# A change to a kernel

A Trainium2 kernel in raw Bass. Each change is traced through the code before it is run; then its result is given, and at the end why.

## The inputs

From the reference program:

~~~python
kernel_name = 'mk_conv_seq_d2_conv_nchw96_r4_8a7427'
~~~

The reference program's inputs, by name, type and shape:

~~~text
x: float32 [32, 24, 56, 56]
L0_conv_conv_w: float32 [24, 1, 7, 7]
L0_conv_conv_b: float32 [24]
L0_conv_ln_g: float32 [24]
L0_conv_ln_b: float32 [24]
L0_conv_w1: float32 [24, 96]
L0_conv_b1: float32 [96]
L0_conv_w2: float32 [96, 24]
L0_conv_b2: float32 [24]
L0_conv_layer_scale: float32 [24, 1, 1]
L1_conv_fc1_w: float32 [24, 24]
L1_conv_fc1_b: float32 [24]
L1_conv_fc1_s: float32 [24]
L1_conv_fc1_t: float32 [24]
L1_conv_ew: float32 [48, 48]
L1_conv_eb: float32 [48]
L1_conv_es: float32 [48]
L1_conv_et: float32 [48]
L1_conv_fc2_w: float32 [24, 48]
L1_conv_fc2_b: float32 [24]
L1_conv_fc2_s: float32 [24]
L1_conv_fc2_t: float32 [24]
~~~

## The kernel

This version passes the check below. Parts that the changes do not touch are left out, as marked.

~~~python
import concourse.bass as bass
import concourse.mybir as mybir
from contextlib import ExitStack
B, C, HW = 32, 24, 56
F = 4 * C
O = 2 * C
KS = 7
PAD = KS // 2
WS = 8
NN = WS * WS
NB = 8
IMG = HW * HW
CHAN = C * IMG
G = 4
Q = B // (2 * G)
SR = WS
L = SR * HW
NS = HW // SR
NI = Q * NS
NSTEP = 2 * NI
WX = HW // WS
NBLK = 4
LB = L // NBLK
NU = NI * WX
GR = 64 + O
W2 = HW // 2
NSH = (KS + 1) // 2
NCB = 4
ICH = B // 2
KC = 64 + HW
ZL = 2 * HW - 1
NEG = -16384.0
NY = 3
COLS = {}
_at = 0
for _name, _n in (("center", 128), ("mean4", G), ("norm4", G), ("ident", 128), ("negi", NN), ("row_j", 1),
                  ("keep", 1), ("one", 1),
                  ("w1", F), ("w2", 32), ("ls_row", 32), ("ln_g", 1), ("ln_b", 1), ("b1", 1), ("b2", 1), ("ls", 1),
                  ("conv_b", C),
                  ("fc1", 128), ("s1", 1), ("b1f", 1), ("t1", 1),
# ... lines 41 to 44 left out
NCOL = _at
def build(nc, x, zfilt, params, out):
    F32, BF, U16 = mybir.dt.float32, mybir.dt.bfloat16, mybir.dt.uint16
    ALU, ACT = mybir.AluOpType, mybir.ActivationFunctionType
    ctx = ExitStack()
    with ctx:
        def sb(name, shape, dt=F32):
            return ctx.enter_context(nc.sbuf_tensor(name, shape, dt))
        def sem(name):
            return ctx.enter_context(nc.semaphore(name))
        def at_least(eng, s, count):
            if isinstance(count, int) and count <= 0:
                return
            eng.wait_ge(s, count)
        conv_d = nc.dram_tensor("conv_d", (C, 2, HW, B, W2), F32, kind="Internal").ap()
        x1_d = nc.dram_tensor("x1_d", (NI, G, 2 * C, L), F32, kind="Internal").ap()
        idx_d = nc.dram_tensor("idx_d", (2 * WX, 128, G * NB), U16, kind="Internal").ap()
        par = sb("par", [128, NCOL])
        def P(name):
            a, n = COLS[name]
            return par[:, a:a + n]
# ... lines 66 to 69 left out
        NBUF = 4
        NH = 4
# ... lines 72 to 86 left out
        b2s = sb("b2s", [128, 1])
        mhalf = sb("mhalf", [128, WX * G])
        c1 = sb("c1", [128, 1])
        wp = sb("wp", [128, 2, 2, O])
        wq = sb("wq", [128, O])
        ws = sb("ws", [128, O])
        f2 = sb("f2", [128, 64])
        c2 = sb("c2", [128, 1])
        identb = sb("identb", [128, 128], BF)
        nidentb = sb("nidentb", [128, 128], BF)
        negb = sb("negb", [128, 2, NN], BF)
        x1t = ht[:, :, :].rearrange("p (b u) l -> p b u l", b=2)
        x1r = xt[:, :, :].rearrange("p (b u) l -> p b u l", b=2)
        outs = x1o[:, :, :].rearrange("p (b u) l -> p b u l", b=2)
        yb = sb("yb", [128, NY, WX, 2, NN])
        xa = sb("xa", [128, 2, WX, 2, NN])
        rnt = sb("rnt", [128, WX, 2, NN])
        xs = sb("xs", [128, 2, WX, 2, NN])
        sq2 = sb("sq2", [128, 2 * L])
# ... lines 106 to 110 left out
        idx = sb("idx", [128, 2, G, NB], U16)
        idxb = sb("idxb", [128, 2, NN, G, NB], U16)
        onehot = sb("onehot", [128, 2, NN, G, NB], BF)
        pb = sb("pb", [128, 2, 3, G, O], BF)
        gel = sb("gel", [GR, 2, G, NN, NB])
        top = sb("top", [GR, 2, G, NN])
        og = sb("og", [GR, 2, G, WX, NN])
        bank = ctx.enter_context(nc.psum_tensor("bank", [128, 8, 512], F32))
        par_in, zeroed, mhalf_set = sem("par_in"), sem("zeroed"), sem("mhalf_set")
        ready, lnb_dot, edge_set = sem("ready"), sem("lnb_dot"), sem("edge_set")
# ... lines 121 to 139 left out
        x1r_in = [sem(f"x1r_in{i}") for i in range(2)]
        final_out = [sem(f"final_out{i}") for i in range(2)]
        idx_out = sem("idx_out")
        half_mm = sem("half_mm")
        idx_in = [sem(f"idx_in{i}") for i in range(2)]
        CL = ICH * W2
        EARLY = (0, 2)
        EB = (0, 1, 5, 6)
        DB = 2
        MA, MB = 7, 4
        ORDER = (0, 3, 2, 1)
        def window(r, a):
            return 2 * a if r == 0 else 3 - 2 * a
        block = ctx.enter_context(nc.Block())
        @block.sync
        def _(sp):
# ... lines 156 to 164 left out
            def store_channel(c, b):
                sp.wait_ge(conv_evac_a, c + 1)
                sp.wait_ge(conv_evac_v, c + 1)
                for p in range(2):
                    sp.dma_start(conv_d[c, p, :, :, :].rearrange("h b v -> h (b v)"), cvo[b][64 * p:64 * p + HW, :]
                                 ).then_inc(conv_out[b], 16)
# ... lines 171 to 201 left out
            def store_x1(i, b):
                sp.wait_ge(x1_dn, 2 * (i + 1))
                for g in range(G):
                    sp.dma_start(x1_d[i, g, :, :].rearrange("(u c) l -> c u l", u=2),
                                 x1o[32 * g:32 * g + C, 2 * b:2 * b + 2, :]).then_inc(x1_out[b], 16)
# ... lines 207 to 220 left out
            def load_iter(i, b):
                at_least(sp, s["fc1_mm"], 2 * (i - 1))
                for g in range(G):
                    sp.dma_start(x1t[32 * g:32 * g + C, b, :, :],
                                 x1_d[i, g, :, :].rearrange("(u c) l -> c u l", u=2)).then_inc(x1t_in[b], 16)
            def load_res(i, b):
                at_least(sp, s["fin_done"], 2 * (i - 1))
                for p in range(2):
                    sp.dma_start(x1r[64 * p:64 * p + 2 * C, b, :, :], x1_d[i, p:G:2, :, :].rearrange("a c l -> c a l")
                                 ).then_inc(x1r_in[b], 16)
            def store_iter(i, b):
                q, st = i // NS, i % NS
                sp.wait_ge(s["fin_done"], 2 * (i + 1))
                for p in range(2):
                    for u in range(2):
# ... lines 236 to 238 left out
            def pass_idx(m, r):
                k = r % 2
                sp.wait_ge(s["idx_done"], G * (m + 1))
                sp.dma_start(idx_d[r % (2 * WX), :, :], idx[:, k, :, :].rearrange("p s k -> p (s k)")
                             ).then_inc(idx_out, 16)
                sp.wait_ge(idx_out, 16 * (m + 1))
                for h in range(2):
                    half = idx_d[r % (2 * WX), NN * h:NN * h + NN, :]
                    spread = bass.AP(tensor=half.tensor, offset=half.offset, ap=[[0, NN], [1, NN * G * NB]])
                    sp.dma_start(idxb[NN * h:NN * h + NN, k, :, :, :].rearrange("p i s k -> p (i s k)"), spread
                                 ).then_inc(idx_in[k], 16)
# ... lines 250 to 276 left out
        def _(pool):
            for b in range(NCB):
                nc.gpsimd.memset(xrow[b][:, :, :], 0.0).then_inc(conv_zeroed, 1)
            nc.gpsimd.memset(mhalf[:, :], -0.5).then_inc(mhalf_set, 1)
            nc.gpsimd.memset(rse[:, :, :, :, :], 0.0)
            nc.gpsimd.memset(rne[:, :, :, :], 1.0)
            for t in (ht, xt):
                last = nc.gpsimd.memset(t[:, :, :], 0.0)
            last.then_inc(zeroed, 1)
            pool.wait_ge(mhalf_set, 1)
            def inv_std(m):
                pool.wait_ge(ve_d, m + 1)
                at_least(pool, rse_d, m)
                nc.gpsimd.tensor_tensor(rs[:, :], ve[:, :], mhalf[0:LB, 0:NBLK * G], ALU.pow).then_inc(pow_d, 1)
            inv_std(0)
            with pool.Fori(1, NSTEP) as m:
                inv_std(m)
            def inv_norm(i):
                pool.wait_ge(s["nv_done"], i + 1)
                at_least(pool, s["rne_done"], i)
                nc.gpsimd.tensor_tensor(rn[:, :], nv[:, :], mhalf[:, :], ALU.pow).then_inc(s["rn_done"], 1)
            def scale_y(i, k):
                lo, hi = ((0, 4), (4, WX))[k]
                pool.wait_ge(s["rnt_done"], 2 * i + (k + 1))
                b, y = i % 2, i % NY
                nc.gpsimd.tensor_tensor(xa[:, b, lo:hi, :, :].rearrange("p w u i -> p (w u i)"),
                                        rnt[:, lo:hi, :, :].rearrange("p w u i -> p (w u i)"),
                                        yb[:, y, lo:hi, :, :].rearrange("p w u i -> p (w u i)"), ALU.mult
                                        ).then_inc(s["xa_done"], 1)
            for i in range(NI):
                inv_norm(i)
                for k in range(2):
                    scale_y(i, k)
        @block.scalar
        def _(act):
            act.wait_ge(par_in, 16)
            def conv_leave(j, b):
                act.wait_ge(conv_mm, NCB * j + (b + 1))
                at_least(act, conv_out[b], 32 * j)
                nc.scalar.activation(cvo[b][:, 0:CL], bank[0:KC, 2 * b, 0:CL], ACT.Identity,
                                     bias=P("conv_b")[0:KC, bass.ds(NCB * j + b, 1)], scale=1.0
                                     ).then_inc(conv_evac_a, 1)
# ... lines 319 to 323 left out
            def square(m, r):
                act.wait_ge(ctr_d, m + 1)
                nc.scalar.activation(sq[:, :], bank[:, 0, 0:L], ACT.Square).then_inc(sq_d, 1)
                at_least(act, hn_d, m - NBUF + 1)
                nc.scalar.copy(hcs[:, r % NBUF, :], bank[:, 0, 0:L]).then_inc(hcs_d, 1)
            def gelu(m, r):
                at_least(act, mm2_d, m - 1)
                for g in range(G):
                    act.wait_ge(mm1_d, G * m + (g + 1))
                    nc.scalar.activation(gl[:, r % 2, g, :], bank[0:F, 3 + g, 0:L], ACT.Gelu, bias=b1s[:, 0:1],
                                         scale=1.0).then_inc(gelu_d, 1)
# ... lines 335 to 345 left out
            def make_y(i, u, where):
                act.wait_ge(s["fc1_mm"], 2 * i + (u + 1))
                nc.scalar.activation(yb[:, i % NY, :, u, :], bank[:, where, 0:L].rearrange("p (w i) -> p w i", w=WX),
                                     ACT.Identity, bias=c1[:, 0:1],
                                     scale=P("s1")).then_inc(s["y_done"], 1)
            def square_y(i):
                act.wait_ge(s["y_done"], 2 * (i + 1))
                nc.scalar.activation(sq2[:, :], yb[:, i % NY, :, :, :].rearrange("p w u i -> p (w u i)"), ACT.Square
                                     ).then_inc(s["ysq_done"], 1)
            def take_norm(i, k, where):
                lo, hi = ((0, 4), (4, WX))[k]
                act.wait_ge(s["rn_mm"], 2 * i + (k + 1))
                nc.scalar.copy(rnt[:, lo:hi, :, :].rearrange("p w u i -> p (w u i)"),
                               bank[:, where, 0:(hi - lo) * 2 * NN]).then_inc(s["rnt_done"], 1)
            def stationary(i, k):
                lo, hi = ((0, 4), (4, WX))[k]
                b = i % 2
                act.wait_ge(s["xa_done"], 2 * i + (k + 1))
                nc.scalar.activation(xs[:, b, lo:hi, :, :].rearrange("p w u i -> p (w u i)"),
                                     xa[:, b, lo:hi, :, :].rearrange("p w u i -> p (w u i)"), ACT.Identity,
                                     bias=P("one"), scale=P("keep")).then_inc(s["xs_done"], 1)
            def self_gelu(i, x):
                act.wait_ge(s["self_mm"], G * i + (x + 1))
                nc.scalar.activation(og[:, i % 2, x, :, :].rearrange("p w i -> p (w i)"),
                                     bank[0:GR, MB if x == 0 else MA, 0:L], ACT.Gelu).then_inc(s["selfg_done"], 1)
            def split(n, k, part, waits, done):
                act.wait_ge(waits, n + 1)
                nc.scalar.copy(pb[:, k, part, :, :].rearrange("p g o -> p (g o)"), bank[:, 3, 0:G * O]
                               ).then_inc(done, 1)
            def edge_gelu(n, k, t):
                act.wait_ge(s["gat_mm"], G * n + (t + 1))
                if t == 0:
                    at_least(act, s["top_done"], n - 1)
                x = ORDER[t]
                nc.scalar.activation(gel[:, k, x, :, :].rearrange("p i k -> p (i k)"), bank[0:GR, EB[x], :], ACT.Gelu
                                     ).then_inc(s["gel_done"], 1)
            def act_slot(n):
                i, wx = divmod(n, WX)
                k = n % 2
                gather, ahead1 = n >= 0, -1 <= n < NU - 1
                if ahead1:
                    split(n + 1, 1 - k, 0, s["p_mm"], s["hi_done"])
                if gather:
                    edge_gelu(n, k, 0)
                    edge_gelu(n, k, 1)
                if ahead1:
                    split(n + 1, 1 - k, 1, s["res1_mm"], s["mid_done"])
                if gather:
                    edge_gelu(n, k, 2)
                    edge_gelu(n, k, 3)
                if ahead1:
                    split(n + 1, 1 - k, 2, s["res2_mm"], s["lo_done"])
                if wx == 0:
                    self_gelu(i, 3)
                    if i + 2 < NI:
                        make_y(i + 2, 0, MB)
                if wx == 3 and i + 2 < NI:
                    make_y(i + 2, 1, MA)
                if wx == 4 and i + 2 < NI:
                    square_y(i + 2)
                if i + 1 < NI:
                    if wx == 1:
                        take_norm(i + 1, 0, MA)
                    if wx == 2:
                        take_norm(i + 1, 1, MA)
                        stationary(i + 1, 0)
                    if wx == 4:
                        self_gelu(i + 1, 0)
                    if wx == 5:
                        self_gelu(i + 1, 1)
                        stationary(i + 1, 1)
                    if wx == 6:
                        self_gelu(i + 1, 2)
            for m in range(NSTEP - NBUF, NSTEP):
                if m + 3 < NSTEP:
                    square(m + 3, m + 3)
# ... lines 422 to 426 left out
            for k in range(2):
                take_norm(0, k, EARLY[k])
            stationary(0, 0)
            make_y(1, 0, MB)
            make_y(1, 1, MA)
            for n in range(-3, NU):
                act_slot(n)
        @block.vector
        def _(dve):
# ... lines 436 to 438 left out
            def duplicate(j, b):
                dve.wait_ge(conv_in[b], 80 * (j + 1))
                nc.vector.tensor_copy(xrow[b][64:64 + HW, :, 0:HW + 2 * PAD - 1], xrow[b][0:HW, :, 1:HW + 2 * PAD]
                                      ).then_inc(conv_dup, 1)
            def conv_leave(j, b):
                dve.wait_ge(conv_mm, NCB * j + (b + 1))
                at_least(dve, conv_out[b], 32 * j)
                nc.vector.tensor_scalar(cvo[b][:, CL:2 * CL], bank[0:KC, 2 * b + 1, 0:CL],
                                        P("conv_b")[0:KC, bass.ds(NCB * j + b, 1)], None, ALU.add
                                        ).then_inc(conv_evac_v, 1)
# ... lines 449 to 452 left out
            def conv_round(j):
                for b in range(NCB):
                    duplicate(j, b)
                    if b < NCB - 1:
                        conv_leave(j - 1, b + 1)
                    else:
                        conv_leave(j, 0)
# ... lines 460 to 468 left out
            nc.vector.tensor_tensor(b2s[:, :], P("b2"), P("ls"), ALU.mult)
            nc.vector.scalar_tensor_tensor(c1[:, :], P("b1f"), P("s1"), P("t1"), ALU.mult, ALU.add)
            esb = P("es_row").unsqueeze(1).broadcast_to([128, G, O])
            nc.vector.tensor_tensor(wp[:, :, :, :].rearrange("p r a o -> p (r a) o"),
                                    P("edge_p").rearrange("p (s o) -> p s o", o=O), esb, ALU.mult)
            nc.vector.tensor_tensor(wq[:, :], P("edge_a"), P("edge_b"), ALU.subtract)
            nc.vector.tensor_tensor(ws[:, :], P("edge_a"), P("es_row"), ALU.mult).then_inc(edge_set, 1)
            dve.wait_ge(edge_set, 1)
            nc.vector.tensor_tensor(wq[:, :], wq[:, :], P("es_row"), ALU.mult)
            nc.vector.tensor_tensor(ws[:, :], ws[:, :], P("edge_t"), ALU.add).then_inc(edge_set, 1)
            dve.wait_ge(edge_set, 2)
            nc.vector.tensor_tensor(wq[:, :], wq[:, :], P("edge_t"), ALU.add)
            nc.vector.tensor_tensor(f2[:, :], P("fc2"), P("s2_row"), ALU.mult)
            nc.vector.scalar_tensor_tensor(c2[:, :], P("b2f"), P("s2"), P("t2"), ALU.mult, ALU.add)
            nc.vector.tensor_copy(identb[:, :], P("ident"))
            nc.vector.tensor_scalar(nidentb[:, :], P("ident"), -1.0, None, ALU.mult)
            nc.vector.tensor_copy(negb[:, :, :], P("negi").unsqueeze(1).broadcast_to([128, 2, NN])).then_inc(ready, 1)
            dve.wait_ge(ready, 1)
            dve.wait_ge(zeroed, 1)
            def add_eps(m):
                dve.wait_ge(var_d, m + 1)
                at_least(dve, pow_d, m)
                nc.vector.tensor_scalar(ve[:, :], bank[0:LB, 2, 0:NBLK * G], 1e-5, None, ALU.add).then_inc(ve_d, 1)
            def spread_std(m, r):
                dve.wait_ge(pow_d, m + 1)
                at_least(dve, rb_d, m - 1)
                nc.vector.tensor_copy(rse[:, r % 2, :, :, 0:C].rearrange("p k g c -> p (k g) c"),
                                      rs[:, :].unsqueeze(2).broadcast_to([LB, NBLK * G, C])).then_inc(rse_d, 1)
            def normalise(m, r):
                dve.wait_ge(rb_d, m + 1)
                dve.wait_ge(hcs_d, m + 1)
                at_least(dve, mm1_d, G * (m - 1))
                nc.vector.tensor_tensor(hn[:, r % 2, :], bank[:, 1, 0:L], hcs[:, r % NBUF, :], ALU.mult
                                        ).then_inc(hn_d, 1)
            def residual(m, r, old):
                dve.wait_ge(mm2_d, m + 1)
                dve.wait_ge(x_in[r % NBUF // 2], 16 * G * (old + 1))
                at_least(dve, x1_out[r % NBUF // 2], 16 * G * old)
                nc.vector.scalar_tensor_tensor(x1o[:, r % NBUF, :], bank[:, 7, 0:L], b2s[:, 0:1],
                                               xt[:, r % NBUF, :], ALU.add, ALU.add).then_inc(x1_dn, 1)
            def mlp_slot(m, r, old, first=False):
                end = NSTEP if isinstance(m, int) else 1 << 30
                now = m if isinstance(m, int) else 0
                if now + 1 < end:
                    normalise(m + 1, r + 1)
                if not first:
                    residual(m - 1, (r - 1) % NBUF, old)
                if now + 2 < end:
                    spread_std(m + 2, r)
                if now + 3 < end:
                    add_eps(m + 3)
# ... lines 520 to 528 left out
            with dve.Fori(1, NSTEP // NBUF - 1) as j:
                for r in range(1, NBUF + 1):
                    mlp_slot(NBUF * j + r, r, j)
            def norms(i, bk=MB):
                dve.wait_ge(s["norm_mm"], i + 1)
                at_least(dve, s["rn_done"], i)
                nc.vector.tensor_scalar(nv[:, :], bank[:, bk, 0:WX * G], 1e-24, None, ALU.max)
                nc.vector.tensor_scalar(hsq[:, :], bank[:, bk, 0:WX * G], -0.5, None, ALU.mult).then_inc(s["nv_done"], 1)
            def spread_norm(i):
                dve.wait_ge(s["rn_done"], i + 1)
                at_least(dve, s["rn_mm"], 2 * i)
                nc.vector.tensor_tensor(hsq[:, :], hsq[:, :], rn[:, :], ALU.mult).then_inc(s["hrn_done"], 1)
                nc.vector.tensor_copy(rne[:, :, :, 0:C].rearrange("p w g c -> p (w g) c"),
                                      rn[:, :].unsqueeze(2).broadcast_to([128, WX * G, C]))
                dve.wait_ge(s["hrn_done"], i + 1)
                nc.vector.tensor_tensor(rne[:, :, :, C].rearrange("p w g -> p (w g)"), hsq[:, :], rn[:, :], ALU.mult
                                        ).then_inc(s["rne_done"], 1)
            def dist_of(t):
                return bank[:, DB, NN * (2 * (t % 2) + t // 2):NN * (2 * (t % 2) + t // 2) + NN]
            def top8(m, k):
                for t in range(G):
                    nc.vector.max(t8[:, k, t, :], dist_of(t)).then_inc(s["t8_done"], 1)
            def find8(m, k):
                for t in range(G):
                    nc.vector.max_index(idx[:, k, t, :], t8[:, k, t, :], dist_of(t)).then_inc(s["idx_done"], 1)
            def make_onehot(m, k, half):
                dve.wait_ge(idx_in[k], 32 * (half + 1))
                nc.vector.tensor_scalar(onehot[:, k, :, :, :].rearrange("p i s k -> p (i s k)"),
                                        idxb[:, k, :, :, :].rearrange("p i s k -> p (i s k)"), P("row_j"), None,
                                        ALU.is_equal).then_inc(s["onehot_done"], 1)
            def reduce(n, k):
                dve.wait_ge(s["gel_done"], G * (n + 1))
                nc.vector.tensor_reduce(top[:, k, :, :], gel[:, k, :, :, :], axis=mybir.AxisListType.X, op=ALU.max
                                        ).then_inc(s["top_done"], 1)
            def with_self(n, k, i, wx, b):
                dve.wait_ge(s["top_done"], n + 1)
                if wx == 0:
                    dve.wait_ge(s["selfg_done"], G * (i + 1))
                here = og[:, b, :, wx, :]
                nc.vector.tensor_tensor(here, here, top[:, k, :, :], ALU.max).then_inc(s["og_done"], 1)
# ... lines 569 to 614 left out
        def _(pe):
# ... lines 616 to 670 left out
            def mlp_slot(m, r, j, first=False):
                end = NSTEP if isinstance(m, int) else 1 << 30
                now = m if isinstance(m, int) else 0
                expand(m, r)
                if now + 1 < end:
                    turn_std(m + 1, r + 1)
                if not first:
                    contract(m - 1, r - 1)
                if now + 3 < end:
                    variance(m + 3)
                if now + 4 < end:
                    centre(m + 4, r + 4, j + (r + 4) // (2 * NH))
# ... lines 683 to 692 left out
            def fc1(i, u, where):
                if u == 0:
                    pe.wait_ge(x1t_in[i % 2], 64 * (i // 2 + 1))
                    at_least(pe, s["nv_done"], i)
                else:
                    at_least(pe, s["rnt_done"], 2 * i)
                mm(bank[:, where, 0:L].rearrange("p (w r c) -> p w r c", w=WX, c=WS), P("fc1"),
                   x1t[:, i % 2, u, :].rearrange("p (r w c) -> p w r c", w=WX, c=WS), start=True, stop=True
                   ).then_inc(s["fc1_mm"], 1)
            def norm(i, where):
                pe.wait_ge(s["ysq_done"], i + 1)
                at_least(pe, s["selfg_done"], G * (i - 1) + 1)
                for w in range(WX):
                    last = mm(bank[:, where, G * w:G * w + G], sq2[:, 128 * w:128 * w + 128], P("norm4"), start=True,
                              stop=True)
                last.then_inc(s["norm_mm"], 1)
            def turn_norm(i, k, where):
                if k == 0:
                    pe.wait_ge(s["rne_done"], i + 1)
                    at_least(pe, s["selfg_done"], G * i)
                elif where == MA:
                    pe.wait_ge(s["rnt_done"], 2 * i + 1)
                lo, hi = ((0, 4), (4, WX))[k]
                for w in range(lo, hi):
                    last = mm(bank[:, where, 128 * (w - lo):128 * (w - lo) + 128],
                              rne[:, w, :, :].rearrange("p g c -> p (g c)"), P("ident"), start=True, stop=True)
                last.then_inc(s["rn_mm"], 1)
            def self_term(i, x):
                if x == 0:
                    pe.wait_ge(s["y_done"], min(2 * (i + 1) + 1, 2 * NI))
                    at_least(pe, s["fin_done"], 2 * (i - 1))
                elif x == 1:
                    pe.wait_ge(s["y_done"], min(2 * (i + 2), 2 * NI))
                    pe.wait_ge(s["rnt_done"], 2 * (i + 1))
                else:
                    pe.wait_ge(s["selfg_done"], G * i + x)
                for u in range(2):
                    last = mm(bank[64 * u:64 * u + O, MB if x == 0 else MA, 0:L], ws[32 * x:32 * x + C + 1, :],
                              yb[32 * x:32 * x + C + 1, i % NY, :, u, :], start=True, stop=True)
                last.then_inc(s["self_mm"], 1)
            def fc2(i, a):
                if a == 0:
                    pe.wait_ge(s["og_done"], WX * (i + 1))
                    pe.wait_ge(s["y_done"], min(2 * (i + 3) + 1, 2 * NI))
                    pe.wait_ge(s["nv_done"], min(i + 3, NI))
                    pe.wait_ge(s["selfg_done"], G * min(i + 2, NI))
                else:
                    pe.wait_ge(s["fin_done"], 2 * i + 1)
                for p in range(2):
                    mm(bank[64 * p:64 * p + 64, MB, 0:L], f2[0:GR, :],
                       og[:, i % 2, 2 * a + p, :, :].rearrange("p w (r c) -> p r w c", c=WS), start=True, stop=True
                       ).then_inc(s["fc2_mm"], 1)
            def dist(m, i, b, wx, a):
                if a == 0:
                    if wx == 0:
                        pe.wait_ge(s["xs_done"], 2 * i + 1)
                    if wx == 4:
                        pe.wait_ge(s["xs_done"], 2 * i + 2)
                    at_least(pe, s["idx_done"], G * m)
                else:
                    pe.wait_ge(half_mm, m + 1)
                mm(bank[:, DB, 2 * NN * a:2 * NN * a + 2 * NN], identb[:, :], negb[:, :, :].rearrange("p u i -> p (u i)"),
                   start=a == 0, stop=False, skip_group_check=True)
                for u in range(2):
                    for r in range(2):
                        g = window(r, a)
                        last = mm(bank[64 * r:64 * r + NN, DB, (2 * a + u) * NN:(2 * a + u + 1) * NN],
                                  xs[32 * g:32 * g + C + 1, b, wx, u, :], xa[32 * g:32 * g + C + 1, b, wx, u, :],
                                  start=False, stop=True, skip_group_check=True)
                last.then_inc(s["dist_mm"] if a == 1 else half_mm, 1)
            def project(m, i, b, wx):
                if wx == 0:
                    pe.wait_ge(s["y_done"], 2 * (i + 1))
                at_least(pe, s["lo_done"], m)
                for u in range(2):
                    for r in range(2):
                        last = mm(bank[64 * r:64 * r + NN, 3, 2 * O * u:2 * O * u + 2 * O], yb[:, b, wx, u, :],
                                  wp[:, r, :, :].rearrange("p a o -> p (a o)"), start=u == 0, stop=False,
                                  skip_group_check=True)
                last.then_inc(s["p_mm"], 1)
            def subtract(n, k, part, waits, done):
                pe.wait_ge(waits, n + 1)
                mm(bank[:, 3, 0:G * O], nidentb[:, :], pb[:, k, part, :, :].rearrange("p g o -> p (g o)"),
                   start=False, stop=part == 1, skip_group_check=True).then_inc(done, 1)
            def node(n, b, wx):
                at_least(pe, s["gel_done"], G * n)
                for u in range(2):
                    for g in range(G):
                        mm(bank[64 * u:64 * u + O, EB[g], :], wq[32 * g:32 * g + C + 1, :],
                           yb[32 * g:32 * g + C + 1, b, wx, u, :].unsqueeze(2).broadcast_to([C + 1, NN, NB]),
                           start=True, stop=False, skip_group_check=True)
            def gather(n, k, a):
                if a == 0:
                    pe.wait_ge(s["lo_done"], n + 1)
                    pe.wait_ge(s["onehot_done"], n + 1)
                for part in range(3):
                    for r in range(2):
                        for u in range(2):
                            last = mm(bank[64 * u:64 * u + O, EB[window(r, a)], :],
                                      pb[64 * r:64 * r + NN, k, part, 2 * u + a, :],
                                      onehot[64 * r:64 * r + NN, k, :, 2 * u + a, :], start=False, stop=part == 2,
                                      skip_group_check=True)
                        if part == 2:
                            last.then_inc(s["gat_mm"], 1)
            def pe_slot(n):
                i, wx = divmod(n, WX)
# ... lines 799 to 809 left out
                    subtract(n + 1, 1 - k, 0, s["hi_done"], s["res1_mm"])
                if gath:
                    gather(n, k, 1)
                if ahead3:
                    dist(n + 3, i3, i3 % 2, wx3, 0)
                if wx == 0:
                    self_term(i, 3)
                if wx == 1 and i + 1 < NI:
                    turn_norm(i + 1, 0, MA)
                if wx == 2 and i + 1 < NI:
                    turn_norm(i + 1, 1, MA)
                if wx == 5 and i + 1 < NI:
                    self_term(i + 1, 1)
                if ahead1:
                    subtract(n + 1, 1 - k, 1, s["mid_done"], s["res2_mm"])
                if ahead3:
                    dist(n + 3, i3, i3 % 2, wx3, 1)
                if wx == 0 and i + 2 < NI:
                    fc1(i + 2, 0, MB)
                if wx == 1 and i >= 1:
# ... lines 830 to 832 left out
                if wx == 3 and i + 2 < NI:
                    fc1(i + 2, 1, MA)
                if wx == 4 and i + 1 < NI:
                    self_term(i + 1, 0)
                if wx == 5 and i + 2 < NI:
                    norm(i + 2, MB)
                if wx == 6 and i + 1 < NI:
                    self_term(i + 1, 2)
            for m in range(NSTEP - 2 * NH, NSTEP):
                mlp_slot(m, m % (2 * NH), m // (2 * NH))
                if m == NSTEP - 3:
# ... lines 844 to 859 left out
def kernel(**inputs):
# ... lines 861 to 866 left out
    def P(name):
        at, n = COLS[name]
        return par[:, at:at + n]
# ... lines 870 to 880 left out
    fc1, ew, fc2 = a["L1_conv_fc1_w"], a["L1_conv_ew"], a["L1_conv_fc2_w"]
    for g in range(G):
# ... lines 883 to 888 left out
        P("t1")[32 * g + C, 0] = 1.0
        P("fc1")[r, r] = fc1.T
        e = 32 * g + C
        at_g = {0: 0, 2: 1, 3: 2, 1: 3}[g] * O
        P("edge_p")[r, at_g:at_g + O] = ew[:, C:].T
        P("edge_a")[r], P("edge_b")[r] = ew[:, :C].T, ew[:, C:].T
        P("edge_a")[e], P("edge_t")[e] = a["L1_conv_eb"], a["L1_conv_et"]
        P("keep")[r, 0], P("one")[e, 0] = 1.0, 1.0
    P("w2")[0:F, 0:C] = w2
    P("b1")[0:F, 0] = a["L0_conv_b1"]
    P("ls_row")[:, 0:C] = a["L0_conv_layer_scale"].reshape(1, C)
    P("conv_b")[:] = a["L0_conv_conv_b"].reshape(1, C)
# ... lines 901 to 913 left out
    args = [nc.dram_tensor("in_" + n, v.shape, mb.dt.float32, kind="ExternalInput").ap() for n, v in arrays.items()]
    args.append(nc.dram_tensor("out0", (B, C, HW, HW), mb.dt.float32, kind="ExternalOutput").ap())
# ... lines 916 to 919 left out
~~~

## The check

Each version is built for the chip and then run in the instruction-level simulator with its race detector on. The run must end, and the outputs must be finite and agree with the reference within bounds. A version can fail by a data race, a semaphore race, a deadlock, NaN or inf, wrong values, a read of memory that it has not written, or a refusal by the build. The simulator fills memory that was never written with NaN and refuses most reads of bytes that still belong to an earlier tile. The race detector takes semaphore waits and drains, with what follows from them, as order. Queue order serves between TensorE's matmuls and transposes, except in the row-tile case below; on another engine it does not order a compute instruction's write after an earlier compute instruction's read, whatever the distance. It also counts as data races, when nothing orders them, two engines on one PSUM bank and 32-partition quadrant, reads included; two matmuls from different row tiles of one tiling mode into one bank and quadrant; and two Pool instructions in which different Q7 cores both read or both write the same 16 partitions, the cores being counted from each operand's start partition. A wait on an engine's compute instruction covers its earlier compute instructions. Most reads of SBUF or PSUM bytes last written under another tensor's name are refused, padding included.

## Change 1, to the kernel above

~~~diff
--- before.py
+++ after.py
@@ -34,7 +34,7 @@
 COLS = {}
 _at = 0
 for _name, _n in (("center", 128), ("mean4", G), ("norm4", G), ("ident", 128), ("negi", NN), ("row_j", 1),
-                  ("keep", 1), ("one", 1),
+                  ("keep", 1), ("one", 1), ("side", 2),
                   ("w1", F), ("w2", 32), ("ls_row", 32), ("ln_g", 1), ("ln_b", 1), ("b1", 1), ("b2", 1), ("ls", 1),
                   ("conv_b", C),
                   ("fc1", 128), ("s1", 1), ("b1f", 1), ("t1", 1),
@@ -58,7 +58,7 @@
             eng.wait_ge(s, count)
         conv_d = nc.dram_tensor("conv_d", (C, 2, HW, B, W2), F32, kind="Internal").ap()
         x1_d = nc.dram_tensor("x1_d", (NI, G, 2 * C, L), F32, kind="Internal").ap()
-        idx_d = nc.dram_tensor("idx_d", (2 * WX, 128, G * NB), U16, kind="Internal").ap()
+        idx_d = nc.dram_tensor("idx_d", (2 * WX, 2, NN, 2, 2 * NB), U16, kind="Internal").ap()
         par = sb("par", [128, NCOL])
         def P(name):
             a, n = COLS[name]
@@ -87,19 +87,20 @@
         b2s = sb("b2s", [128, 1])
         mhalf = sb("mhalf", [128, WX * G])
         c1 = sb("c1", [128, 1])
-        wp = sb("wp", [128, 2, 2, O])
+        wp = sb("wp", [128, G, O])
         wq = sb("wq", [128, O])
         ws = sb("ws", [128, O])
-        f2 = sb("f2", [128, 64])
+        f2 = sb("f2", [128, 2, 64])
         c2 = sb("c2", [128, 1])
         identb = sb("identb", [128, 128], BF)
         nidentb = sb("nidentb", [128, 128], BF)
-        negb = sb("negb", [128, 2, NN], BF)
+        negb = sb("negb", [128, G, NN], BF)
         x1t = ht[:, :, :].rearrange("p (b u) l -> p b u l", b=2)
         x1r = xt[:, :, :].rearrange("p (b u) l -> p b u l", b=2)
         outs = x1o[:, :, :].rearrange("p (b u) l -> p b u l", b=2)
         yb = sb("yb", [128, NY, WX, 2, NN])
-        xa = sb("xa", [128, 2, WX, 2, NN])
+        xc = sb("xc", [128, WX, 2, NN])
+        xa = sb("xa", [128, 2, WX, 2, 2, NN])
         rnt = sb("rnt", [128, WX, 2, NN])
         xs = sb("xs", [128, 2, WX, 2, NN])
         sq2 = sb("sq2", [128, 2 * L])
@@ -140,16 +141,12 @@
         x1r_in = [sem(f"x1r_in{i}") for i in range(2)]
         final_out = [sem(f"final_out{i}") for i in range(2)]
         idx_out = sem("idx_out")
-        half_mm = sem("half_mm")
         idx_in = [sem(f"idx_in{i}") for i in range(2)]
         CL = ICH * W2
         EARLY = (0, 2)
         EB = (0, 1, 5, 6)
         DB = 2
         MA, MB = 7, 4
-        ORDER = (0, 3, 2, 1)
-        def window(r, a):
-            return 2 * a if r == 0 else 3 - 2 * a
         block = ctx.enter_context(nc.Block())
         @block.sync
         def _(sp):
@@ -239,11 +236,13 @@
             def pass_idx(m, r):
                 k = r % 2
                 sp.wait_ge(s["idx_done"], G * (m + 1))
-                sp.dma_start(idx_d[r % (2 * WX), :, :], idx[:, k, :, :].rearrange("p s k -> p (s k)")
-                             ).then_inc(idx_out, 16)
-                sp.wait_ge(idx_out, 16 * (m + 1))
+                for p in range(2):
+                    sp.dma_start(idx_d[r % (2 * WX), :, :, p, :].rearrange("u i e -> i u e"),
+                                 idx[NN * p:NN * p + NN, k, :, :].rearrange("p (u t) e -> p u (t e)", u=2)
+                                 ).then_inc(idx_out, 16)
+                sp.wait_ge(idx_out, 32 * (m + 1))
                 for h in range(2):
-                    half = idx_d[r % (2 * WX), NN * h:NN * h + NN, :]
+                    half = idx_d[r % (2 * WX), h, :, :, :]
                     spread = bass.AP(tensor=half.tensor, offset=half.offset, ap=[[0, NN], [1, NN * G * NB]])
                     sp.dma_start(idxb[NN * h:NN * h + NN, k, :, :, :].rearrange("p i s k -> p (i s k)"), spread
                                  ).then_inc(idx_in[k], 16)
@@ -298,8 +297,9 @@
             def scale_y(i, k):
                 lo, hi = ((0, 4), (4, WX))[k]
                 pool.wait_ge(s["rnt_done"], 2 * i + (k + 1))
-                b, y = i % 2, i % NY
-                nc.gpsimd.tensor_tensor(xa[:, b, lo:hi, :, :].rearrange("p w u i -> p (w u i)"),
+                at_least(pool, s["xs_done"], 6 * (i - 1) + 3 * (k + 1))
+                y = i % NY
+                nc.gpsimd.tensor_tensor(xc[:, lo:hi, :, :].rearrange("p w u i -> p (w u i)"),
                                         rnt[:, lo:hi, :, :].rearrange("p w u i -> p (w u i)"),
                                         yb[:, y, lo:hi, :, :].rearrange("p w u i -> p (w u i)"), ALU.mult
                                         ).then_inc(s["xa_done"], 1)
@@ -359,15 +359,20 @@
                                bank[:, where, 0:(hi - lo) * 2 * NN]).then_inc(s["rnt_done"], 1)
             def stationary(i, k):
                 lo, hi = ((0, 4), (4, WX))[k]
-                b = i % 2
                 act.wait_ge(s["xa_done"], 2 * i + (k + 1))
-                nc.scalar.activation(xs[:, b, lo:hi, :, :].rearrange("p w u i -> p (w u i)"),
-                                     xa[:, b, lo:hi, :, :].rearrange("p w u i -> p (w u i)"), ACT.Identity,
+                nc.scalar.activation(xs[:, i % 2, lo:hi, :, :].rearrange("p w u i -> p (w u i)"),
+                                     xc[:, lo:hi, :, :].rearrange("p w u i -> p (w u i)"), ACT.Identity,
                                      bias=P("one"), scale=P("keep")).then_inc(s["xs_done"], 1)
+            def one_side(i, k, t):
+                lo, hi = ((0, 4), (4, WX))[k]
+                act.wait_ge(s["xa_done"], 2 * i + (k + 1))
+                nc.scalar.activation(xa[:, i % 2, lo:hi, :, t, :].rearrange("p w u i -> p (w u) i"),
+                                     xc[:, lo:hi, :, :].rearrange("p w u i -> p (w u) i"), ACT.Copy,
+                                     scale=P("side")[:, t:t + 1]).then_inc(s["xs_done"], 1)
             def self_gelu(i, x):
                 act.wait_ge(s["self_mm"], G * i + (x + 1))
                 nc.scalar.activation(og[:, i % 2, x, :, :].rearrange("p w i -> p (w i)"),
-                                     bank[0:GR, MB if x == 0 else MA, 0:L], ACT.Gelu).then_inc(s["selfg_done"], 1)
+                                     bank[0:GR, (MA, MB)[x % 2], 0:L], ACT.Gelu).then_inc(s["selfg_done"], 1)
             def split(n, k, part, waits, done):
                 act.wait_ge(waits, n + 1)
                 nc.scalar.copy(pb[:, k, part, :, :].rearrange("p g o -> p (g o)"), bank[:, 3, 0:G * O]
@@ -376,8 +381,7 @@
                 act.wait_ge(s["gat_mm"], G * n + (t + 1))
                 if t == 0:
                     at_least(act, s["top_done"], n - 1)
-                x = ORDER[t]
-                nc.scalar.activation(gel[:, k, x, :, :].rearrange("p i k -> p (i k)"), bank[0:GR, EB[x], :], ACT.Gelu
+                nc.scalar.activation(gel[:, k, t, :, :].rearrange("p i k -> p (i k)"), bank[0:GR, EB[t], :], ACT.Gelu
                                      ).then_inc(s["gel_done"], 1)
             def act_slot(n):
                 i, wx = divmod(n, WX)
@@ -396,26 +400,30 @@
                 if ahead1:
                     split(n + 1, 1 - k, 2, s["res2_mm"], s["lo_done"])
                 if wx == 0:
-                    self_gelu(i, 3)
+                    one_side(i, 1, 0)
+                    one_side(i, 1, 1)
                     if i + 2 < NI:
                         make_y(i + 2, 0, MB)
+                if wx == 1 and i + 1 < NI:
+                    take_norm(i + 1, 0, MA)
+                if wx == 2 and i + 1 < NI:
+                    take_norm(i + 1, 1, MA)
+                    stationary(i + 1, 0)
+                    one_side(i + 1, 0, 0)
+                if wx == 3 and i + 1 < NI:
+                    one_side(i + 1, 0, 1)
                 if wx == 3 and i + 2 < NI:
                     make_y(i + 2, 1, MA)
                 if wx == 4 and i + 2 < NI:
                     square_y(i + 2)
-                if i + 1 < NI:
-                    if wx == 1:
-                        take_norm(i + 1, 0, MA)
-                    if wx == 2:
-                        take_norm(i + 1, 1, MA)
-                        stationary(i + 1, 0)
-                    if wx == 4:
-                        self_gelu(i + 1, 0)
-                    if wx == 5:
-                        self_gelu(i + 1, 1)
-                        stationary(i + 1, 1)
-                    if wx == 6:
-                        self_gelu(i + 1, 2)
+                if wx == 4 and i + 1 < NI:
+                    self_gelu(i + 1, 0)
+                if wx == 5 and i + 1 < NI:
+                    self_gelu(i + 1, 1)
+                    stationary(i + 1, 1)
+                if wx == 6 and i + 1 < NI:
+                    self_gelu(i + 1, 2)
+                    self_gelu(i + 1, 3)
             for m in range(NSTEP - NBUF, NSTEP):
                 if m + 3 < NSTEP:
                     square(m + 3, m + 3)
@@ -427,6 +435,8 @@
             for k in range(2):
                 take_norm(0, k, EARLY[k])
             stationary(0, 0)
+            one_side(0, 0, 0)
+            one_side(0, 0, 1)
             make_y(1, 0, MB)
             make_y(1, 1, MA)
             for n in range(-3, NU):
@@ -469,8 +479,7 @@
             nc.vector.tensor_tensor(b2s[:, :], P("b2"), P("ls"), ALU.mult)
             nc.vector.scalar_tensor_tensor(c1[:, :], P("b1f"), P("s1"), P("t1"), ALU.mult, ALU.add)
             esb = P("es_row").unsqueeze(1).broadcast_to([128, G, O])
-            nc.vector.tensor_tensor(wp[:, :, :, :].rearrange("p r a o -> p (r a) o"),
-                                    P("edge_p").rearrange("p (s o) -> p s o", o=O), esb, ALU.mult)
+            nc.vector.tensor_tensor(wp[:, :, :], P("edge_p").rearrange("p (s o) -> p s o", o=O), esb, ALU.mult)
             nc.vector.tensor_tensor(wq[:, :], P("edge_a"), P("edge_b"), ALU.subtract)
             nc.vector.tensor_tensor(ws[:, :], P("edge_a"), P("es_row"), ALU.mult).then_inc(edge_set, 1)
             dve.wait_ge(edge_set, 1)
@@ -478,11 +487,15 @@
             nc.vector.tensor_tensor(ws[:, :], ws[:, :], P("edge_t"), ALU.add).then_inc(edge_set, 1)
             dve.wait_ge(edge_set, 2)
             nc.vector.tensor_tensor(wq[:, :], wq[:, :], P("edge_t"), ALU.add)
-            nc.vector.tensor_tensor(f2[:, :], P("fc2"), P("s2_row"), ALU.mult)
+            nc.vector.tensor_tensor(f2[:, 0, :], P("fc2"), P("s2_row"), ALU.mult)
+            for k in range(2):
+                nc.vector.tensor_tensor(f2[:, 1, C * k:C * (k + 1)], P("fc2")[:, C * (1 - k):C * (2 - k)],
+                                        P("s2_row")[:, C * (1 - k):C * (2 - k)], ALU.mult)
+            nc.vector.tensor_tensor(f2[:, 1, 2 * C:64], P("fc2")[:, 2 * C:64], P("s2_row")[:, 2 * C:64], ALU.mult)
             nc.vector.scalar_tensor_tensor(c2[:, :], P("b2f"), P("s2"), P("t2"), ALU.mult, ALU.add)
             nc.vector.tensor_copy(identb[:, :], P("ident"))
             nc.vector.tensor_scalar(nidentb[:, :], P("ident"), -1.0, None, ALU.mult)
-            nc.vector.tensor_copy(negb[:, :, :], P("negi").unsqueeze(1).broadcast_to([128, 2, NN])).then_inc(ready, 1)
+            nc.vector.tensor_copy(negb[:, :, :], P("negi").unsqueeze(1).broadcast_to([128, G, NN])).then_inc(ready, 1)
             dve.wait_ge(ready, 1)
             dve.wait_ge(zeroed, 1)
             def add_eps(m):
@@ -529,7 +542,7 @@
             with dve.Fori(1, NSTEP // NBUF - 1) as j:
                 for r in range(1, NBUF + 1):
                     mlp_slot(NBUF * j + r, r, j)
-            def norms(i, bk=MB):
+            def norms(i, bk=MA):
                 dve.wait_ge(s["norm_mm"], i + 1)
                 at_least(dve, s["rn_done"], i)
                 nc.vector.tensor_scalar(nv[:, :], bank[:, bk, 0:WX * G], 1e-24, None, ALU.max)
@@ -544,7 +557,7 @@
                 nc.vector.tensor_tensor(rne[:, :, :, C].rearrange("p w g -> p (w g)"), hsq[:, :], rn[:, :], ALU.mult
                                         ).then_inc(s["rne_done"], 1)
             def dist_of(t):
-                return bank[:, DB, NN * (2 * (t % 2) + t // 2):NN * (2 * (t % 2) + t // 2) + NN]
+                return bank[:, DB, NN * t:NN * t + NN]
             def top8(m, k):
                 for t in range(G):
                     nc.vector.max(t8[:, k, t, :], dist_of(t)).then_inc(s["t8_done"], 1)
@@ -693,7 +706,7 @@
             def fc1(i, u, where):
                 if u == 0:
                     pe.wait_ge(x1t_in[i % 2], 64 * (i // 2 + 1))
-                    at_least(pe, s["nv_done"], i)
+                    at_least(pe, s["selfg_done"], G * (i - 1))
                 else:
                     at_least(pe, s["rnt_done"], 2 * i)
                 mm(bank[:, where, 0:L].rearrange("p (w r c) -> p w r c", w=WX, c=WS), P("fc1"),
@@ -717,59 +730,54 @@
                     last = mm(bank[:, where, 128 * (w - lo):128 * (w - lo) + 128],
                               rne[:, w, :, :].rearrange("p g c -> p (g c)"), P("ident"), start=True, stop=True)
                 last.then_inc(s["rn_mm"], 1)
-            def self_term(i, x):
-                if x == 0:
-                    pe.wait_ge(s["y_done"], min(2 * (i + 1) + 1, 2 * NI))
-                    at_least(pe, s["fin_done"], 2 * (i - 1))
-                elif x == 1:
+            def self_terms(i, q):
+                if q == 0:
                     pe.wait_ge(s["y_done"], min(2 * (i + 2), 2 * NI))
                     pe.wait_ge(s["rnt_done"], 2 * (i + 1))
+                    at_least(pe, s["fin_done"], 2 * (i - 1))
                 else:
-                    pe.wait_ge(s["selfg_done"], G * i + x)
+                    pe.wait_ge(s["nv_done"], min(i + 2, NI))
+                    pe.wait_ge(s["selfg_done"], G * i + 2)
                 for u in range(2):
-                    last = mm(bank[64 * u:64 * u + O, MB if x == 0 else MA, 0:L], ws[32 * x:32 * x + C + 1, :],
-                              yb[32 * x:32 * x + C + 1, i % NY, :, u, :], start=True, stop=True)
-                last.then_inc(s["self_mm"], 1)
+                    for x in (2 * q, 2 * q + 1):
+                        h = u ^ (x % 2)
+                        last = mm(bank[64 * h:64 * h + O, (MA, MB)[x % 2], 0:L], ws[32 * x:32 * x + C + 1, :],
+                                  yb[32 * x:32 * x + C + 1, i % NY, :, u, :], start=True, stop=True)
+                        if u == 1:
+                            last.then_inc(s["self_mm"], 1)
             def fc2(i, a):
                 if a == 0:
                     pe.wait_ge(s["og_done"], WX * (i + 1))
                     pe.wait_ge(s["y_done"], min(2 * (i + 3) + 1, 2 * NI))
-                    pe.wait_ge(s["nv_done"], min(i + 3, NI))
                     pe.wait_ge(s["selfg_done"], G * min(i + 2, NI))
                 else:
                     pe.wait_ge(s["fin_done"], 2 * i + 1)
                 for p in range(2):
-                    mm(bank[64 * p:64 * p + 64, MB, 0:L], f2[0:GR, :],
+                    mm(bank[64 * p:64 * p + 64, MB, 0:L], f2[0:GR, p, :],
                        og[:, i % 2, 2 * a + p, :, :].rearrange("p w (r c) -> p r w c", c=WS), start=True, stop=True
                        ).then_inc(s["fc2_mm"], 1)
-            def dist(m, i, b, wx, a):
-                if a == 0:
-                    if wx == 0:
-                        pe.wait_ge(s["xs_done"], 2 * i + 1)
-                    if wx == 4:
-                        pe.wait_ge(s["xs_done"], 2 * i + 2)
-                    at_least(pe, s["idx_done"], G * m)
-                else:
-                    pe.wait_ge(half_mm, m + 1)
-                mm(bank[:, DB, 2 * NN * a:2 * NN * a + 2 * NN], identb[:, :], negb[:, :, :].rearrange("p u i -> p (u i)"),
-                   start=a == 0, stop=False, skip_group_check=True)
+            def dist(m, i, b, wx):
+                if wx == 0:
+                    pe.wait_ge(s["xs_done"], 6 * i + 3)
+                if wx == 4:
+                    pe.wait_ge(s["xs_done"], 6 * i + 6)
+                at_least(pe, s["idx_done"], G * m)
+                mm(bank[:, DB, 0:G * NN], identb[:, :], negb[:, :, :].rearrange("p t i -> p (t i)"), start=True, stop=False,
+                   skip_group_check=True)
                 for u in range(2):
-                    for r in range(2):
-                        g = window(r, a)
-                        last = mm(bank[64 * r:64 * r + NN, DB, (2 * a + u) * NN:(2 * a + u + 1) * NN],
-                                  xs[32 * g:32 * g + C + 1, b, wx, u, :], xa[32 * g:32 * g + C + 1, b, wx, u, :],
+                    for p in range(2):
+                        last = mm(bank[64 * p:64 * p + NN, DB, 2 * NN * u:2 * NN * u + 2 * NN],
+                                  xs[64 * p:64 * p + 64, b, wx, u, :],
+                                  xa[64 * p:64 * p + 64, b, wx, u, :, :].rearrange("p t i -> p (t i)"),
                                   start=False, stop=True, skip_group_check=True)
-                last.then_inc(s["dist_mm"] if a == 1 else half_mm, 1)
+                last.then_inc(s["dist_mm"], 1)
             def project(m, i, b, wx):
                 if wx == 0:
                     pe.wait_ge(s["y_done"], 2 * (i + 1))
                 at_least(pe, s["lo_done"], m)
-                for u in range(2):
-                    for r in range(2):
-                        last = mm(bank[64 * r:64 * r + NN, 3, 2 * O * u:2 * O * u + 2 * O], yb[:, b, wx, u, :],
-                                  wp[:, r, :, :].rearrange("p a o -> p (a o)"), start=u == 0, stop=False,
-                                  skip_group_check=True)
-                last.then_inc(s["p_mm"], 1)
+                mm(bank[:, 3, 0:G * O], yb[:, b, wx, :, :].rearrange("p u i -> p (u i)"),
+                   wp[:, :, :].rearrange("p g o -> p (g o)"), start=True, stop=False, skip_group_check=True
+                   ).then_inc(s["p_mm"], 1)
             def subtract(n, k, part, waits, done):
                 pe.wait_ge(waits, n + 1)
                 mm(bank[:, 3, 0:G * O], nidentb[:, :], pb[:, k, part, :, :].rearrange("p g o -> p (g o)"),
@@ -778,7 +786,8 @@
                 at_least(pe, s["gel_done"], G * n)
                 for u in range(2):
                     for g in range(G):
-                        mm(bank[64 * u:64 * u + O, EB[g], :], wq[32 * g:32 * g + C + 1, :],
+                        h = u ^ (g % 2)
+                        mm(bank[64 * h:64 * h + O, EB[g], :], wq[32 * g:32 * g + C + 1, :],
                            yb[32 * g:32 * g + C + 1, b, wx, u, :].unsqueeze(2).broadcast_to([C + 1, NN, NB]),
                            start=True, stop=False, skip_group_check=True)
             def gather(n, k, a):
@@ -786,11 +795,11 @@
                     pe.wait_ge(s["lo_done"], n + 1)
                     pe.wait_ge(s["onehot_done"], n + 1)
                 for part in range(3):
-                    for r in range(2):
+                    for g in (2 * a, 2 * a + 1):
                         for u in range(2):
-                            last = mm(bank[64 * u:64 * u + O, EB[window(r, a)], :],
-                                      pb[64 * r:64 * r + NN, k, part, 2 * u + a, :],
-                                      onehot[64 * r:64 * r + NN, k, :, 2 * u + a, :], start=False, stop=part == 2,
+                            h = u ^ (g % 2)
+                            last = mm(bank[64 * h:64 * h + O, EB[g], :], pb[64 * u:64 * u + NN, k, part, g, :],
+                                      onehot[64 * u:64 * u + NN, k, :, g, :], start=False, stop=part == 2,
                                       skip_group_check=True)
                         if part == 2:
                             last.then_inc(s["gat_mm"], 1)
@@ -810,20 +819,14 @@
                     subtract(n + 1, 1 - k, 0, s["hi_done"], s["res1_mm"])
                 if gath:
                     gather(n, k, 1)
-                if ahead3:
-                    dist(n + 3, i3, i3 % 2, wx3, 0)
-                if wx == 0:
-                    self_term(i, 3)
                 if wx == 1 and i + 1 < NI:
                     turn_norm(i + 1, 0, MA)
                 if wx == 2 and i + 1 < NI:
                     turn_norm(i + 1, 1, MA)
-                if wx == 5 and i + 1 < NI:
-                    self_term(i + 1, 1)
+                if ahead3:
+                    dist(n + 3, i3, i3 % 2, wx3)
                 if ahead1:
                     subtract(n + 1, 1 - k, 1, s["mid_done"], s["res2_mm"])
-                if ahead3:
-                    dist(n + 3, i3, i3 % 2, wx3, 1)
                 if wx == 0 and i + 2 < NI:
                     fc1(i + 2, 0, MB)
                 if wx == 1 and i >= 1:
@@ -833,11 +836,11 @@
                 if wx == 3 and i + 2 < NI:
                     fc1(i + 2, 1, MA)
                 if wx == 4 and i + 1 < NI:
-                    self_term(i + 1, 0)
+                    self_terms(i + 1, 0)
                 if wx == 5 and i + 2 < NI:
-                    norm(i + 2, MB)
+                    norm(i + 2, MA)
                 if wx == 6 and i + 1 < NI:
-                    self_term(i + 1, 2)
+                    self_terms(i + 1, 1)
             for m in range(NSTEP - 2 * NH, NSTEP):
                 mlp_slot(m, m % (2 * NH), m // (2 * NH))
                 if m == NSTEP - 3:
@@ -889,11 +892,12 @@
         P("t1")[32 * g + C, 0] = 1.0
         P("fc1")[r, r] = fc1.T
         e = 32 * g + C
-        at_g = {0: 0, 2: 1, 3: 2, 1: 3}[g] * O
+        at_g = g * O
         P("edge_p")[r, at_g:at_g + O] = ew[:, C:].T
         P("edge_a")[r], P("edge_b")[r] = ew[:, :C].T, ew[:, C:].T
         P("edge_a")[e], P("edge_t")[e] = a["L1_conv_eb"], a["L1_conv_et"]
         P("keep")[r, 0], P("one")[e, 0] = 1.0, 1.0
+        P("side")[32 * g:32 * g + 32, g % 2] = 1.0
     P("w2")[0:F, 0:C] = w2
     P("b1")[0:F, 0] = a["L0_conv_b1"]
     P("ls_row")[:, 0:C] = a["L0_conv_layer_scale"].reshape(1, C)
~~~

### Trace

1. The diff in order:
- `COLS` gains `side` (2 columns).
- `idx_d` is reshaped to (14, 2, 64, 2, 16).
- `wp` becomes [128, 4, O], `f2` [128, 2, 64], `negb` [128, 4, 64]. `xc` is new and single-buffered; `xa` gains a side axis.
- `half_mm`, `ORDER` and `window` go.
- `pass_idx` uses two stores, with `idx_out` at 32 per step.
- `scale_y` writes `xc` with an added `xs_done` wait. `stationary` reads `xc`, and `one_side` is added on `xs_done`.
- `self_gelu` banks become (MA, MB)[x % 2]; `edge_gelu` is in group order; `act_slot` is reordered.
- `wp`, `f2` and `negb` preparation changes, as do the `norms` default bank and `dist_of`.
- On TensorE, `fc1`, `self_terms`, `fc2`, `dist`, `project`, `node`, `gather` and `pe_slot` change.
- `edge_p` columns go into group order, and `side` is filled.

2. Distances. For p=1, t=0, u=1 the stationary operand is `xs[64:128, b, wx, 1, :]`, carrying groups 2 and 3. `xa[..., 0, :]` is `xc` times `side[:, 0]`, which is 1 on rows 64..95 and 0 on 96..127. The sum over 64 rows is therefore group 2 alone, at columns 128..191 of rows 64..127. Are pad rows finite? `xs` pads have keep 0 and one 0; `yb` pads come from a full 128-row `fc1` and `c1`; `rne` pads were set to 1.0. All are finite, so they add zero. Row C has xs = 1 through `one`, and xa keeps the norm term through `side`, which covers all 32 rows. The values hold.

3. Do row tiles collide in bank DB, now that `half_mm` is gone? Row tile p=0 writes partitions 0..63 and p=1 writes 64..127, for both u. Quadrants never coincide. The identity matmul has K=128, a different mode, and precedes them in queue order. Its start clears the bank once over all four quadrants, and later ones use start=False. The bits stay set for 256 columns, so accumulation is right.

4. Index path. `dist_of(t)` is columns 64t, t = 2u + side, rows 64p + i. Store p writes `idx_d[r, u, i, p, (side e)]`. Half h is contiguous i, p, side, e, that is i, g, e with g = 2p + side. `spread` reads 64*32 = 2048 elements, exactly that half. `idxb[64h+j, k, i, g, e]` thus holds batch half h, group g. At m=0 `idx_out` reaches 32, at m=1 64; both waits ask for the whole total, so partial DMA increments cannot satisfy them. `idx_in` still gains 32 per use.

5. Projection. One matmul takes `yb[:, b, wx, (u i)]`, M=128, N=192 fp32 = 768 bytes, within a bank. Rows are 64u+i, columns g*O+o since `at_g = g * O`. `gather` reads `pb[64u.., g]` with `onehot[64u.., g]`, consistent. The output goes to h = u ^ (g%2): for g=1, u=0 writes half 1 and u=1 half 0. Within bank EB[g] the two row tiles use different quadrants. `node` uses the same h, with one row tile per bank. `gat_mm` rises in order g=0,1,2,3, matching `edge_gelu` t and EB[t].

6. Output mixing. Odd groups have the batch halves swapped in `gel`, `top` and `og`. `self_terms` uses the same h. `fc2` uses `f2[:, p, :]` with p the parity of 2a+p. For p=1, columns 0:C take fc2 columns C:2C, the other row half; columns C:2C take 0:C. The filling of `fc2` is left out, but a half-block layout by u is what the two output batches need. The swap restores order. Pad columns 48..63 are also written.

7. Can `xc` be overwritten early? ScalarE's `xs_done` order is stationary(i,0), one_side(i,0,0), one_side(i,0,1), stationary(i,1), one_side(i,1,0), one_side(i,1,1). Reads of `xc[0:4]` for i end at 6i+3, reads of the rest at 6i+6. `scale_y(i,0)` waits 6(i-1)+3 and `scale_y(i,1)` 6(i-1)+6. For i=0 these are -3 and 0, skipped; for i=1, 3 and 6; for i=27, 159 and 162. This closes.

8. Availability: the prologue gives 3. n=-3 is (i=-1, wx=4), so n=-2 gives 4 and n=0 gives 6. dist for window 4 is issued in slot 1 and needs 6, which ScalarE posts in slot 0 ahead of its `make_y`. dist for (1, 0) is issued in slot 4 and needs 9, posted at wx 3. No cycle. `xa[i%2]` is rewritten from slot 7(i-1)+2, after ScalarE has waited on gathers of later slots than dist of i-2. Those gathers follow that dist in the queue, so the order is covered.

9. Bank MA over an iteration i: turn_norm(i+1,0), turn_norm(i+1,1), fc1(i+2,1), self x=0, norm(i+2), self x=2. The guards are `selfg_done` G*(i+1) with `rne_done`; `rnt_done`; `rnt_done` 2(i+2); `y_done` 2(i+3); `selfg_done` G*(i+1)+1; `nv_done` i+3. The last is posted by the second VectorE read of the bank. Each covers the preceding reader.

10. Bank MB: fc1(i+2,0), fc2(i-1,0/1), self x=1, self x=3. Guards: `selfg_done` G*(i+1) covers self_gelu(i,3); fc2(i-1,0) waits `y_done` 2(i+2)+1; self waits `fin_done` 2i; x=3 waits `selfg_done` G*(i+1)+2, after x=1. Inside one `self_terms`, even x uses MA only and odd x MB only, so row tiles do not share a bank. ScalarE reads MA while MB is written. Clean.

11. Does the moved `nv_done` wait deadlock? self_terms(i+1,1), ending slot 6, needs norms(i+2), whose matmul ended slot 5. Everything VectorE needs in slot 6 (gathers, dist) precedes this wait in the TensorE slot. The place of `norms` in `dve_slot` is left out. A place late in the next wx=0 slot would hang; one at wx 5 or 6 would not. Likewise norm(0)'s bank and the explicit argument of the first `norms` are left out, as is fc1(1,0)'s position, which lost its `nv_done` wait.

12. `turn_norm` now precedes dist, but the old `dist_mm` increment already came after it, so VectorE sees no new dependence.

13. Operand rules. `one_side` views merge: the w stride is 256 and the u stride 128, so (w u) is regular. Copy with a per-partition scale fits scale*in. Growth is about 11 KiB of SBUF; the total cannot be formed. Same-engine VectorE writes to `f2` and `wp` are covered by `ready`.

14. No fault is found. The riskiest new access is the Pool write of single-buffered `xc`, closed by `at_least(pool, s["xs_done"], 6 * (i - 1) + 3 * (k + 1))`. The residual doubt is the hidden placement of `norms` and the prologue banks. The forecast is a pass.

Verdict before the run: it passes the check (chance of passing: 77 in 100).

### Result

The version passed the check. It also gave the right result on a Trainium2 chip.

## Why change 1 passed

A near version deadlocked:

~~~text
DeadlockException: Deadlock detected!
simulate(): machine quiescent with 62 timeline(s) still parked — deadlock:
  core 0 I-11654: parked on SemWait { wait: SyncWait { sync_type: semaphore, id: 165, ant_name: Some("g_selfg_done"), wait_mode: sem_ge_imm, wait_value: Some(8), wait_reg: None }, receive_overhead_ns: 29 }
  core 0 I-2340: parked on SemWait { wait: SyncWait { sync_type: semaphore, id: 150, ant_name: Some("g_rnt_done"), wait_mode: sem_ge_imm, wait_value: Some(3), wait_reg: None }, receive_overhead_ns: 8 }
[cut]
~~~

From that version to this one:

~~~diff
--- before.py
+++ after.py
@@ -707,6 +707,5 @@
                 if u == 0:
                     pe.wait_ge(x1t_in[i % 2], 64 * (i // 2 + 1))
-                    if i >= 2:
-                        pe.wait_ge(s["selfg_done"], G * i)
+                    at_least(pe, s["selfg_done"], G * (i - 1))
                 else:
                     at_least(pe, s["rnt_done"], 2 * i)
~~~

The place where the near version failed is the reuse of bank MB by `fc1(i + 2, 0, MB)` in slot wx 0. The change replaces its `nv_done` wait by `at_least(pe, s["selfg_done"], G * (i - 1))`.

For `fc1(2, 0)`, in slot 0, the wait asks for 4. The fourth count is `self_gelu(0, 3)`, the last reader of MB. Its matmul is in `self_terms(0, 1)`, issued in slot -1, so the count can arrive and the bank is free. In general the wait is G*(i+1), posted one slot earlier.

The near version waits for `G * i`, which is 8 for `fc1(2, 0)`. Counts 5 to 8 need `self_terms(1, 0)` in slot 4 and `self_terms(1, 1)` in slot 6. Both stand behind `fc1` in the same TensorE stream, so the stream waits on its own later work. The message shows this: I-11654 is parked on `g_selfg_done` at 8.

I-2340, parked on `g_rnt_done` at 3, is likely Pool's `scale_y(1, 0)`. Its count comes from `take_norm(1, 0)`, which needs `turn_norm(1, 0)` in slot 1, also behind the parked `fc1`.

The deciding rule is in the code: a wait may ask only for counts whose producers do not depend on later instructions of the waiting stream. The message confirms it.

The trace in hindsight. The forecast was right. Step 10 decided the MB question: it matched G*(i+1) with `self_gelu(i,3)`, which shows bank safety. It did not trace that this count is posted before slot wx 0, the point on which the near version failed; steps 8 and 11 made that kind of check, for `xs_done` and `nv_done` only. 

Step 11 left open the place of `norms` in `dve_slot`, the bank of the first norm and the position of `fc1(1,0)`. Step 6 rested on the unprinted filling of `fc2`, and step 13 on a space total that could not be formed. The simulator pass settles these for the checker, and the correct chip result shows that the run ended with right values there.

To carry over. When a bank's reuse guard moves to another semaphore in a software-pipelined kernel, compute the count for the first guarded call. Check that it covers the last reader and that its producers are issued before the wait in the same TensorE stream.
